# A change to a kernel

A Trainium2 kernel in Tile. Each change is traced through the code before it is run; then its result is given, and at the end why.

## The kernel

This version passes the check below. Parts that the changes do not touch are left out, as marked.

~~~python
import math
from contextlib import ExitStack
import concourse.bass as bass
import concourse.tile as tile
from concourse import mybir
from concourse.bass import ds
from concourse.masks import make_identity
from concourse._compat import with_exitstack
F32 = mybir.dt.float32
BF16 = mybir.dt.bfloat16
I32 = mybir.dt.int32
AF = mybir.ActivationFunctionType
ALU = mybir.AluOpType
AX = mybir.AxisListType
D = 256
H = 8
C = D // H
ED = 64
# ... lines 19 to 32 stand in the diff
    nc = tc.nc
    N = a["x"].shape[0]
    B = a["dst"].shape[0]
    NBLK = N // NB
    assert NBLK * NB == N
    PSUM = bass.MemoryType.PSUM
    dram = ctx.enter_context(tc.tile_pool(name="dram", bufs=1, space=bass.MemoryType.DRAM))
    const = ctx.enter_context(tc.tile_pool(name="const", bufs=1))
    kv_d = dram.tile([N, 2 * D], F32, name="kv_d")
    q_d = dram.tile([N + W, 5 * D // 2], F32, name="q_d")
    rn_d = dram.tile([N, 2 * D], F32, name="rn_d")
    at_d = dram.tile([N, D], F32, name="at_d")
    ident = const.tile([128, 128], F32, name="ident")
    make_identity(nc, ident)
    ident_h = const.tile([128, 128], BF16, name="ident_h")
    nc.vector.tensor_copy(ident_h, ident)
    eps = const.tile([128, 1], F32, name="eps")
    nc.vector.memset(eps, EPS)
    def layernorm(pool, dst, src, n):
        st = pool.tile([NB, n, 6], F32, name="ln_st")
        mv = pool.tile([NB, n, 2], F32, name="ln_mv")
        for j in range(n):
            nc.vector.bn_stats(st[:, j, :], src[:, j, :])
        for j in range(n):
            nc.vector.bn_aggr(mv[:, j, :], st[:, j, :])
        rs = pool.tile([NB, n], F32, name="ln_rs")
        nc.scalar.activation(rs, mv[:, :, 1], AF.Sqrt, bias=eps[:NB])
        nc.vector.reciprocal(rs, rs)
# ... lines 61 to 81 stand in the diff
            n = min(128, B - g * 128)
# ... lines 83 to 100 stand in the diff
            for t in range(T):
                tp = lkp.tile([128, 2, 128], F32, name="tp")
# ... lines 103 to 133 stand in the diff
        nc.vector.memset(ones, 1.0)
# ... lines 135 to 181 stand in the diff
        nc.vector.memset(zq, 0.0)
        nc.sync.dma_start(q_d[N : N + W, :], zq)
        for b in range(NBLK):
            rows = slice(b * NB, (b + 1) * NB)
            xt = p1.tile([NB, 1, D], F32, name="xt")
            nc.sync.dma_start(xt[:, 0, :], a["x"][rows, :])
            rn = p1.tile([NB, 2, D], F32, name="rn")
            layernorm(p1, rn[:, 1:2, :], xt, 1)
            tp = p1_tr.tile([128, 2, NB], F32, name="tp")
            for k in range(2):
                nc.tensor.transpose(tp[:, k, :], rn[:, 1, k * 128 : (k + 1) * 128], ident[:NB, :NB])
            xT = p1.tile([128, 2, NB], F32, name="xT")
            nc.scalar.copy(xT, tp)
            qs = p1_mm.tile([NB, 2 * D], F32, name="qs")
            kv = p1_mm.tile([NB, 2 * D], F32, name="kv")
            for ps, c0 in ((qs, 0), (kv, 2 * D)):
                for k in range(2):
                    nc.tensor.matmul(ps, xT[:, k, :], wp[:, k, c0 : c0 + 2 * D], start=(k == 0), stop=(k == 1))
            qt = p1.tile([NB, 5 * D // 2], F32, name="qt")
            nc.vector.scalar_tensor_tensor(qt[:, 0:D], qs[:, 0:D], scale, bp[:, 0:D], op0=ALU.mult, op1=ALU.add)
            nc.vector.tensor_tensor(rn[:, 0, :], qs[:, D:], bp[:, D : 2 * D], ALU.add)
            kvt = p1.tile([NB, 2 * D], F32, name="kvt")
            nc.vector.tensor_tensor(kvt, kv, bp[:, 2 * D :], ALU.add)
            q3 = qt[:, D:].bitcast(BF16)
            nc.scalar.copy(q3[:, 0:D], qt[:, 0:D])
            qr = p1.tile([NB, D], F32, name="qr")
            nc.gpsimd.tensor_tensor(qr, qt[:, 0:D], q3[:, 0:D], ALU.subtract)
            nc.scalar.copy(q3[:, D : 2 * D], qr)
            nc.gpsimd.tensor_tensor(q3[:, 2 * D :], qr, q3[:, D : 2 * D], ALU.subtract)
            nc.scalar.dma_start(q_d[rows, :], qt)
# ... lines 212 to 224 stand in the diff
        web = fc.tile([128, H // 2, 2 * C], F32, name="web")
        nc.vector.memset(web, 0.0)
        for i in range(2):
            nc.sync.dma_start(web[i * ED : (i + 1) * ED, :, i * C : (i + 1) * C],
                              a["weT"].rearrange("d (j i c) -> i d j c", i=2, c=C)[i])
        K = ED + H + W
        v1 = fc.tile([128, H], F32, name="v1")
        nc.gpsimd.iota(v1, pattern=[[1, H]], base=ED, channel_multiplier=-1, allow_small_or_imprecise_dtypes=True)
        nc.vector.tensor_scalar(v1, v1, 0.0, None, op0=ALU.is_equal)
# ... lines 234 to 253 stand in the diff
                tc.tile_pool(name="f_o", bufs=1, space=PSUM) as f_o, \
                tc.tile_pool(name="f_g", bufs=1, space=PSUM) as f_g:
# ... lines 256 to 354 stand in the diff
                if 0 <= i - 1 < B:
                    soft(i - 1)
                if 0 <= i - 2 < B:
                    gather(i - 2)
        with tc.tile_pool(name="fm", bufs=2) as fm, tc.tile_pool(name="fm_ps", bufs=2, space=PSUM) as fmp:
            for b in range(NBLK):
                A = fm.tile([NB, 2, H * PR], F32, name="A")
                for s in range(2):
                    nc.gpsimd.indirect_dma_start(out=A[:, s, :], out_offset=None, in_=part_d.rearrange("r h w -> r (h w)"),
                                                 in_offset=bass.IndirectOffsetOnAxis(ap=idp[:NB, b, s : s + 1], axis=0))
                A4 = A.rearrange("p s (h w) -> p s h w", w=PR)
                nm = fm.tile([NB, H], F32, name="nm")
                nc.vector.tensor_tensor(nm, A4[:, 0, :, PR - 1], A4[:, 1, :, PR - 1], ALU.min)
                w = fm.tile([NB, 2, H], F32, name="w")
                nc.vector.tensor_tensor(w, nm.rearrange("p (o h) -> p o h", o=1).to_broadcast([NB, 2, H]),
                                        A4[:, :, :, PR - 1], ALU.subtract)
                nc.scalar.activation(w, w, AF.Exp)
                ws = fm.tile([NB, 2, H], F32, name="ws")
                nc.vector.tensor_tensor(ws, w, A4[:, :, :, PR - 2], ALU.mult)
                den = fm.tile([NB, H], F32, name="den")
# ... lines 375 to 403 stand in the diff
        nodes = gen.tile([128, NBLK, 2], F32, name="nodes")
        with tc.tile_pool(name="rng", bufs=1) as rng, tc.tile_pool(name="rng_ps", bufs=1, space=PSUM) as rps:
            G = (B + 127) // 128
            FAR = float(2 * B + 2)
            dmin = rng.tile([128, G], F32, name="dmin")
            dmax = rng.tile([128, G], F32, name="dmax")
            nc.vector.memset(dmin, 1.0e9)
            nc.vector.memset(dmax, -1.0e9)
            for g in range(G):
                n = min(128, B - g * 128)
                dt = rng.tile([128, BE], I32, name="dt", bufs=2)
                nc.sync.dma_start(dt[:n], a["dst"][g * 128 : g * 128 + n, :])
                nc.vector.tensor_reduce(dmin[:n, g : g + 1], dt[:n], AX.X, ALU.min)
                nc.vector.tensor_reduce(dmax[:n, g : g + 1], dt[:n], AX.X, ALU.max)
            nc.gpsimd.iota(nodes[:, :, 0], pattern=[[NB, NBLK]], base=0, channel_multiplier=1,
                           allow_small_or_imprecise_dtypes=True)
            nc.gpsimd.iota(nodes[:, :, 1], pattern=[[NB, NBLK]], base=0, channel_multiplier=0,
                           allow_small_or_imprecise_dtypes=True)
            first = rng.tile([128, NBLK], F32, name="first")
            nc.vector.tensor_copy(first, nodes[:, :, 1])
            last = rng.tile([128, NBLK], F32, name="last")
            nc.vector.tensor_scalar(last, first, float(NB - 1), None, op0=ALU.add)
            num = rng.tile([128, G], F32, name="num")
            nc.gpsimd.iota(num, pattern=[[128, G]], base=0, channel_multiplier=1,
                           allow_small_or_imprecise_dtypes=True)
            num_f = rng.tile([128, G], F32, name="num_f")
            nc.vector.tensor_scalar(num_f, num, FAR, None, op0=ALU.subtract)
            num_1 = rng.tile([128, G], F32, name="num_1")
            nc.vector.tensor_scalar(num_1, num, 1.0, None, op0=ALU.add)
            lo = rng.tile([128, NBLK], F32, name="lo")
            hi = rng.tile([128, NBLK], F32, name="hi")
            nc.vector.memset(lo, FAR)
            nc.vector.memset(hi, 0.0)
            for g in range(G):
                gs = slice(g, g + 1)
                ge = rng.tile([128, NBLK], F32, name="ge", bufs=2)
                nc.vector.tensor_scalar(ge, last, dmin[:, gs], None, op0=ALU.is_ge)
                hit = rng.tile([128, NBLK], F32, name="hit", bufs=2)
# ... lines 442 to 447 left out
            for i, (v, op) in enumerate(((lo, ALU.min), (hi, ALU.max))):
                tp = rps.tile([NBLK, 128], F32, name="tp")
                nc.tensor.transpose(tp, v, ident)
                nc.vector.tensor_reduce(lh[:, i : i + 1], tp, AX.X, op)
            row = rng.tile([1, 2, NBLK], F32, name="row")
            for i in range(2):
                tp = rps.tile([1, NBLK], F32, name="tr")
# ... lines 455 to 459 left out
        with tc.tile_pool(name="p2c", bufs=1) as p2c, tc.tile_pool(name="p2l", bufs=2) as p2l, \
                tc.tile_pool(name="p2", bufs=2) as p2, \
                tc.tile_pool(name="ps_eq", bufs=2, space=PSUM) as ps_eq, \
                tc.tile_pool(name="ps_mx", bufs=2, space=PSUM) as ps_mx, \
                tc.tile_pool(name="ps_1", bufs=1, space=PSUM) as ps_1:
# ... lines 465 to 467 left out
            sf = p2c.tile([2 * H, H], F32, name="sf")
            nc.vector.tensor_tensor(sf, ident[: 2 * H, 0:H], ident[: 2 * H, H : 2 * H], ALU.add)
            nc.vector.tensor_copy(sel, sf.rearrange("p (h o) -> p h o", o=1).to_broadcast([2 * H, H, NB]))
            iota = p2c.tile([128, NB], F32, name="iota")
            nc.gpsimd.iota(iota, pattern=[[1, NB]], base=0, channel_multiplier=0,
                           allow_small_or_imprecise_dtypes=True)
# ... lines 474 to 478 left out
            with tc.For_i(0, NBLK, 1) as b:
# ... lines 480 to 486 left out
                def load(pipe, iv):
                    i = nc.s_assert_within(lo_b + iv, 0, B - 1)
                    sd = pipe.intermediate_tile([128, 2, T], I32, name="sd")
                    ea = pipe.intermediate_tile([128, T, ED], F32, name="ea")
                    dr = pipe.intermediate_tile([NB, BE], I32, name="dr")
                    kv = pipe.intermediate_tile([128, T, 2, D], F32, name="kv")
                    nc.sync.dma_start(sd, a["sd"][ds(i, 1)].rearrange("o p s t -> (o p) s t"))
                    nc.scalar.dma_start(dr, a["dst"][ds(i, 1), :].to_broadcast([NB, BE]))
                    nc.sync.dma_start(ea, a["edge"][ds(i, 1)].rearrange("o p t d -> (o p) t d"))
                    for t in range(T):
                        nc.gpsimd.indirect_dma_start(
                            out=kv[:, t].rearrange("p s d -> p (s d)"), out_offset=None, in_=kv_d,
                            in_offset=bass.IndirectOffsetOnAxis(ap=sd[:, 0, t : t + 1], axis=0))
                    return sd, ea, dr, kv
                def score(pipe, iv, loaded):
                    sd, ea, dr, kv = loaded
                    toN = pipe.intermediate_tile([NB, T, 128], F32, name="toN")
                    nc.vector.tensor_scalar(toN, dr.rearrange("n (e t) -> n t e", t=T), blk[:NB, 0:1], None,
                                            op0=ALU.is_equal)
                    off = pipe.intermediate_tile([NB, T * 128], BF16, name="off")
                    nc.vector.tensor_scalar(off, toN.rearrange("n t e -> n (t e)"), 1.0, -NEG,
                                            op0=ALU.subtract, op1=ALU.mult)
# ... lines 509 to 511 left out
                    nc.vector.tensor_tensor(
                        toE, ids.rearrange("p (o n) -> p o n", o=1).to_broadcast([128, T, NB]),
                        dc.rearrange("p (t o) -> p t o", o=1).to_broadcast([128, T, NB]), ALU.is_equal)
                    aT_ps = ps_1.tile([ED, T, 128], F32, name="aT_ps")
                    for t in range(T):
                        nc.tensor.transpose(aT_ps[:, t, :], ea[:, t, :], ident)
                    aT = p2.tile([ED, T, 128], F32, name="aT")
                    nc.scalar.copy(aT, aT_ps)
                    e_sb = p2.tile([128, T, D], F32, name="e_sb")
                    prod = p2.tile([128, T, D], F32, name="prod")
                    for t in range(T):
                        eq = ps_eq.tile([128, 2, D], F32, name="eq")
                        nc.tensor.matmul(eq[:, 0, :], aT[:, t, :], we, start=True, stop=True)
# ... lines 525 to 537 stand in the diff
                    split = p2.tile([128, T, 2, H], BF16, name="split")
                    nc.vector.tensor_copy(split[:, :, 0, :], al)
                    nc.vector.tensor_tensor(split[:, :, 1, :], al, split[:, :, 0, :], ALU.subtract)
                    alT_ps = ps_1.tile([2 * H, T, 128], BF16, name="alT_ps")
                    for t in range(T):
                        nc.tensor.transpose(alT_ps[:, t, :], split[:, t].rearrange("p s h -> p (s h)"), ident_h)
                    alT = p2.tile([2 * H, T * 128], BF16, name="alT")
                    nc.scalar.copy(alT, alT_ps.rearrange("p t e -> p (t e)"))
                    mn = p2.tile([NB, H], F32, name="mn")
                    for h in range(H):
# ... lines 548 to 550 left out
                        nc.vector.tensor_tensor_reduce(junk, mx, off, 1.0, m[:, h : h + 1], ALU.add, ALU.max,
# ... lines 552 to 554 left out
                    nc.scalar.activation(c, c, AF.Exp)
# ... lines 556 to 560 left out
                    nc.vector.tensor_tensor(sh, al, me, ALU.subtract)
                    wv = p2.tile([128, T * H, C + 1], F32, name="wv")
                    nc.scalar.activation(wv[:, :, C], sh.rearrange("p t h -> p (t h)"), AF.Exp)
                    nc.gpsimd.tensor_tensor(wv[:, :, 0:C], ve.rearrange("p t (h c) -> p (t h) c", c=C),
                                            wv[:, :, C : C + 1].to_broadcast([128, T * H, C]), ALU.mult)
                    ag = ps_1.tile([NB, H * (C + 1)], F32, name="ag")
# ... lines 567 to 569 left out
                    nc.vector.tensor_tensor(acc, acc, c.rearrange("p (h o) -> p h o", o=1)
                                            .to_broadcast([NB, H, C + 1]), ALU.mult)
                    nc.vector.tensor_tensor(acc, acc, ag.rearrange("p (h c) -> p h c", c=C + 1), ALU.add)
# ... lines 573 to 576 left out
                at = p2.tile([NB, H, C], F32, name="at")
# ... lines 578 to 586 left out
    with tc.tile_pool(name="p3c", bufs=1) as p3c, tc.tile_pool(name="p3", bufs=2) as p3, \
            tc.tile_pool(name="p3_tr", bufs=2, space=PSUM) as p3_tr, \
            tc.tile_pool(name="p3_mm", bufs=2, space=PSUM) as p3_mm, \
            tc.tile_pool(name="p3_tk", bufs=2, space=PSUM) as p3_tk, \
            tc.tile_pool(name="p3_ex", bufs=1, space=PSUM) as p3_ex:
# ... lines 592 to 612 left out
        rows_sb = p3c.tile([NB, a["rows"].shape[1]], F32, name="rows_sb")
        nc.sync.dma_start(rows_sb, a["rows"].to_broadcast([NB, a["rows"].shape[1]]))
        row = {n: rows_sb[:, i * D : (i + 1) * D] for i, n in enumerate(ROWS[:-1])}
# ... lines 616 to 626 left out
        for b0 in range(0, NBLK, 2):
            n = min(2, NBLK - b0)
            M = n * NB
# ... lines 630 to 636 left out
            at = p3.tile([NB, n, D], F32, name="at", tag="at")
# ... lines 638 to 661 left out
                tp = p3_tr.tile([128, 2, M], F32, name="tp", tag="tp")
# ... lines 663 to 745 left out
                e1 = p3.tile([128, M], F32, name="e1", tag="e1")
# ... lines 747 to 761 left out
def kernel(**inputs):
# ... lines 763 to 768 left out
    N, E = v["x"].shape[0], v["src"].shape[0]
    B = -(-E // BE)
# ... lines 771 to 774 left out
    edge = np.zeros((B * BE, ED), v["edge_attr_64"].dtype)
# ... lines 776 to 779 left out
    rows = {**gnn, **ffn, "wb1": wb[:D], "wb2": wb[D : 2 * D], "wb3": wb[2 * D :]}
# ... lines 781 to 807 left out
~~~

## The check

Each version is built for the chip and then run in the instruction-level simulator with its race detector on. The run must end, and the outputs must be finite and agree with the reference within bounds. A version can fail by a data race, a semaphore race, a deadlock, NaN or inf, wrong values, a read of memory that it has not written, or a refusal by the build. The simulator fills memory that was never written with NaN and refuses most reads of bytes that still belong to an earlier tile. Tile gives a tile its slot at its first write; tiles of one tag take their slots in the order in which the code first writes them, while other ready work may be reordered; a deadlock over slots is found when the kernel is built.

## Change 1, to the kernel above

~~~diff
--- before.py
+++ after.py
@@ -19,14 +19,15 @@
 FF = 4 * D
 NE = 4
 NB = 125
-T = 3
+T = 4
 BE = 128 * T
 NEG = -1.0e30
 EPS = 1e-5
-W = 16
-GB = 8
+W = 8
+GQ = 4
 XW = 2 * D + ED + H + W
-PR = 2 * C + ED + 2
+PR = C + ED + 2
+KV_COLUMNS = [(0, 0, 512), (512, 512, 128), (768, 640, 64), (640, 704, 128), (832, 832, 192)]
 ROWS = ["ln1_g", "ln1_b", "ln2_g", "ln2_b", "b2", "sb3", "wb1", "wb2", "wb3", "gb"]
 @with_exitstack
 def gnn_moe_layer(ctx: ExitStack, tc: tile.TileContext, a: dict, out: bass.AP):
@@ -61,21 +62,30 @@
         for j in range(n):
             nc.vector.tensor_scalar(dst[:, j, :], src[:, j, :], mv[:, j, 0:1], rs[:, j : j + 1],
                                     op0=ALU.subtract, op1=ALU.mult)
-    NG = (B + GB - 1) // GB
+    NT = B * T
+    NG = (B + GQ - 1) // GQ
     tab = ctx.enter_context(tc.tile_pool(name="tab", bufs=1))
-    srcT = tab.tile([128, T, B], I32, name="srcT")
+    srcT = tab.tile([128, B, T], I32, name="srcT")
     relT = tab.tile([128, B, T], F32, name="relT")
     idq = tab.tile([128, NG], I32, name="idq")
     idp = tab.tile([128, NBLK, 2], I32, name="idp")
     jcol = tab.tile([128, 1], F32, name="jcol")
     flag = tab.tile([1, 1], I32, name="flag")
-    rel_d = dram.tile([B, T * 128], BF16, name="rel_d")
+    rel_d = dram.tile([T, B, 128], BF16, name="rel_d")
     with tc.tile_pool(name="lk", bufs=1) as lk, tc.tile_pool(name="lk2", bufs=2) as lk2, \
             tc.tile_pool(name="lk_ps", bufs=2, space=PSUM) as lkp:
         G = (B + 127) // 128
-        F = lk.tile([128, NG * GB], F32, name="F")
-        L = lk.tile([128, NG * GB], F32, name="L")
-        nc.vector.memset(F, 0.0)
+        S = NT // NBLK
+        SLACK = 24
+        WIN = S + (NT - S * NBLK) + 2 * SLACK
+        PL = SLACK + 1
+        NP = PL + max(NT, S * (NBLK - 1) + WIN) + 1
+        F = lk.tile([128, NP], F32, name="F")
+        L = lk.tile([128, NP], F32, name="L")
+        for v in (F, L):
+            nc.vector.memset(v[:, :PL], -1.0)
+            nc.vector.memset(v[:, PL + NT :], 1.0e6)
+        Ft, Lt = F[:, PL : PL + NT], L[:, PL : PL + NT]
         dm = lk.tile([128, G, 2], F32, name="dm")
         nc.vector.memset(dm, 0.0)
         for g in range(G):
@@ -83,18 +93,17 @@
             gs = slice(g * 128, g * 128 + n)
             sdt = lk2.tile([128, 128, 2, T], I32, name="sdt")
             nc.sync.dma_start(sdt[:n], a["sd"][gs])
-            df = lk2.tile([128, 128, T], F32, name="df")
-            nc.vector.tensor_copy(df[:n], sdt[:n, :, 1, :])
+            df = lk2.tile([128, T, 128], F32, name="df")
+            flat = df.rearrange("b t e -> b (t e)")
+            nc.vector.tensor_copy(df[:n].rearrange("b t (p s) -> b (t p) s", s=T), sdt[:n, :, 1, :])
             sf = lk2.tile([128, T, 128], F32, name="sf")
-            nc.vector.tensor_copy(sf[:n], sdt[:n, :, 0, :].rearrange("b p t -> b t p"))
+            nc.vector.tensor_copy(sf[:n].rearrange("b t (p s) -> b (t p) s", s=T), sdt[:n, :, 0, :])
             rel = lk2.tile([128, T, 128], F32, name="rel")
-            nc.vector.tensor_scalar(rel[:n], df[:n].rearrange("b p t -> b t p"), df[:n, 0, 0:1], None,
-                                    op0=ALU.subtract)
-            relb = lk2.tile([128, T * 128], BF16, name="relb")
-            nc.vector.tensor_copy(relb[:n], rel[:n].rearrange("b t p -> b (t p)"))
-            nc.scalar.dma_start(rel_d[gs, :], relb[:n])
+            nc.vector.tensor_tensor(rel[:n], df[:n], df[:n, :, 0:1].to_broadcast([n, T, 128]), ALU.subtract)
+            relb = lk2.tile([128, T, 128], BF16, name="relb")
+            nc.vector.tensor_copy(relb[:n], rel[:n])
+            nc.scalar.dma_start(rel_d[:, gs, :].rearrange("t b e -> b t e"), relb[:n])
             dd = lk2.tile([128, T * 128 - 1], F32, name="dd")
-            flat = df.rearrange("b p t -> b (p t)")
             nc.vector.tensor_tensor(dd[:n], flat[:n, 1:], flat[:n, : T * 128 - 1], ALU.subtract)
             nc.vector.tensor_reduce(dm[:n, g, 0:1], dd[:n], AX.X, ALU.max)
             nc.vector.tensor_reduce(dm[:n, g, 1:2], dd[:n], AX.X, ALU.min)
@@ -103,31 +112,44 @@
                 nc.tensor.transpose(tp[:, 0, :n], rel[:n, t, :], ident[:n, :n])
                 nc.tensor.transpose(tp[:, 1, :n], sf[:n, t, :], ident[:n, :n])
                 nc.vector.tensor_copy(relT[:, gs, t], tp[:, 0, :n])
-                nc.vector.tensor_copy(srcT[:, t, gs], tp[:, 1, :n])
-            for v, e in ((F, flat[:n, 0:1]), (L, flat[:n, T * 128 - 1 : T * 128])):
-                eb = lk2.tile([128, 128], F32, name="eb")
-                nc.vector.tensor_copy(eb[:n], e.to_broadcast([n, 128]))
-                bc = lkp.tile([128, 128], F32, name="bc")
-                nc.tensor.matmul(bc[:, :n], eb[:n], ident[:n, :n], start=True, stop=True)
-                nc.vector.tensor_copy(v[:, gs], bc[:, :n])
-        bad = lk.tile([128, 8], F32, name="bad")
-        ext = lk.tile([128, 8], F32, name="ext")
-        d1 = lk.tile([128, B], F32, name="d1")
-        nc.vector.tensor_reduce(ext[:, 0:1], dm[:, :, 0], AX.X, ALU.max)
-        nc.vector.tensor_reduce(ext[:, 1:2], dm[:, :, 1], AX.X, ALU.min)
-        nc.vector.tensor_tensor(d1, L[:, :B], F[:, :B], ALU.subtract)
-        nc.vector.tensor_reduce(ext[:, 2:3], d1, AX.X, ALU.max)
-        nc.vector.tensor_tensor(d1[:, 1:], F[:, 1:B], L[:, : B - 1], ALU.subtract)
-        nc.vector.tensor_reduce(ext[:, 3:4], d1[:, 1:], AX.X, ALU.max)
-        nc.vector.tensor_reduce(ext[:, 4:5], d1[:, 1:], AX.X, ALU.min)
-        nc.vector.tensor_tensor(d1[:, 2:], F[:, 2:B], L[:, : B - 2], ALU.subtract)
-        nc.vector.tensor_reduce(ext[:, 5:6], d1[:, 2:], AX.X, ALU.min)
-        nc.vector.tensor_copy(ext[:, 6:7], F[:, 0:1])
-        nc.vector.tensor_copy(ext[:, 7:8], L[:, B - 1 : B])
-        for i, (op, v) in enumerate(((ALU.is_gt, 1.0), (ALU.is_lt, 0.0), (ALU.is_gt, W - 1.0), (ALU.is_gt, 1.0),
-                                     (ALU.is_lt, 0.0), (ALU.is_lt, 1.0), (ALU.not_equal, 0.0),
-                                     (ALU.is_lt, N - 1.0))):
-            nc.vector.tensor_scalar(bad[:, i : i + 1], ext[:, i : i + 1], v, None, op0=op)
+                nc.vector.tensor_copy(srcT[:, gs, t], tp[:, 1, :n])
+            for v, e in ((Ft, 0), (Lt, 127)):
+                for t in range(T):
+                    eb = lk2.tile([128, 128], F32, name="eb")
+                    nc.vector.tensor_copy(eb[:n], df[:n, t, e : e + 1].to_broadcast([n, 128]))
+                    bc = lkp.tile([128, 128], F32, name="bc")
+                    nc.tensor.matmul(bc[:, :n], eb[:n], ident[:n, :n], start=True, stop=True)
+                    nc.vector.tensor_copy(v.rearrange("p (b t) -> p b t", t=T)[:, gs, t], bc[:, :n])
+        def seen(v, off):
+            return bass.AP(v.tensor, v[:, off : off + 1].offset, [v.ap[0], (S, NBLK), (1, 1)])
+        d1 = lk.tile([128, NT], F32, name="d1")
+        nid = lk.tile([128, NBLK], F32, name="nid")
+        nc.gpsimd.iota(nid, pattern=[[NB, NBLK]], base=0, channel_multiplier=1, allow_small_or_imprecise_dtypes=True)
+        n0 = lk.tile([128, NBLK], F32, name="n0")
+        nc.gpsimd.iota(n0, pattern=[[NB, NBLK]], base=0, channel_multiplier=0, allow_small_or_imprecise_dtypes=True)
+        e1 = lk.tile([128, NBLK, 1], F32, name="e1")
+        nb3 = n0.rearrange("p (b o) -> p b o", o=1)
+        checks = (
+            (None, dm[:, :, 0], None, ALU.max, ALU.is_gt, 1.0),
+            (None, dm[:, :, 1], None, ALU.min, ALU.is_lt, 0.0),
+            (d1, Lt, Ft, ALU.max, ALU.is_gt, W - 1.0),
+            (d1[:, 1:], Ft[:, 1:], Lt[:, : NT - 1], ALU.max, ALU.is_gt, 1.0),
+            (d1[:, 1:], Ft[:, 1:], Lt[:, : NT - 1], ALU.min, ALU.is_lt, 0.0),
+            (d1[:, 2:], Ft[:, 2:], Lt[:, : NT - 2], ALU.min, ALU.is_lt, 1.0),
+            (None, Ft[:, 0:1], None, ALU.max, ALU.is_gt, 0.0),
+            (None, Ft[:, 0:1], None, ALU.min, ALU.is_lt, 0.0),
+            (None, Lt[:, NT - 1 :], None, ALU.min, ALU.is_lt, N - 1.0),
+            (e1, seen(L, 0), nb3, ALU.max, ALU.is_gt, -1.0),
+            (e1, seen(F, WIN + 1), nb3, ALU.min, ALU.is_lt, float(NB)),
+        )
+        bad = lk.tile([128, len(checks)], F32, name="bad")
+        ext = lk.tile([128, len(checks)], F32, name="ext")
+        for i, (d, u, v, red, op, lim) in enumerate(checks):
+            if v is not None:
+                nc.vector.tensor_tensor(d, u, v, ALU.subtract)
+                u = d
+            nc.vector.tensor_reduce(ext[:, i : i + 1], u, AX.XY if len(u.shape) > 2 else AX.X, red)
+            nc.vector.tensor_scalar(bad[:, i : i + 1], ext[:, i : i + 1], lim, None, op0=op)
         nbad = lk.tile([128, 1], F32, name="nbad")
         nc.vector.tensor_reduce(nbad, bad, AX.X, ALU.add)
         ones = lk.tile([128, 1], F32, name="ones")
@@ -135,47 +157,61 @@
         tot = lkp.tile([1, 1], F32, name="tot", bufs=1)
         nc.tensor.matmul(tot, nbad, ones, start=True, stop=True)
         nc.vector.tensor_scalar(flag, tot, 0.5, None, op0=ALU.is_lt)
-        pb = lk.tile([128, GB], F32, name="pb")
-        nc.gpsimd.iota(pb, pattern=[[-W, GB]], base=0, channel_multiplier=1, allow_small_or_imprecise_dtypes=True)
-        own = lk.tile([128, GB], F32, name="own")
+        pb = lk.tile([128, GQ * T], F32, name="pb")
+        nc.gpsimd.iota(pb, pattern=[[-W, GQ * T]], base=0, channel_multiplier=1, allow_small_or_imprecise_dtypes=True)
+        own = lk.tile([128, GQ * T], F32, name="own")
         nc.vector.tensor_scalar(own, pb, 0.0, None, op0=ALU.is_ge)
         nc.vector.scalar_tensor_tensor(own, pb, float(W), own, op0=ALU.is_lt, op1=ALU.mult)
         nc.vector.tensor_tensor(pb, pb, own, ALU.mult)
         nc.vector.tensor_reduce(jcol, pb, AX.X, ALU.add)
-        fo = lk.tile([128, NG, GB], F32, name="fo")
-        nc.vector.tensor_tensor(fo, F.rearrange("p (g b) -> p g b", b=GB),
-                                own.rearrange("p (o b) -> p o b", o=1).to_broadcast([128, NG, GB]), ALU.mult)
+        fp = lk.tile([128, NG * GQ * T], F32, name="fp")
+        nc.vector.memset(fp[:, NT:], 0.0)
+        nc.vector.tensor_copy(fp[:, :NT], Ft)
+        for q in range(GQ):
+            nc.vector.tensor_tensor(
+                fp.rearrange("p (g q t) -> p g q t", q=GQ, t=T)[:, :, q, :],
+                fp.rearrange("p (g q t) -> p g q t", q=GQ, t=T)[:, :, q, :],
+                own.rearrange("p (o t q) -> p o t q", o=1, q=GQ)[:, :, :, q].to_broadcast([128, NG, T]), ALU.mult)
         fq = lk.tile([128, NG], F32, name="fq")
-        nc.vector.tensor_reduce(fq, fo, AX.X, ALU.add)
+        nc.vector.tensor_reduce(fq, fp.rearrange("p (g s) -> p g s", s=GQ * T), AX.X, ALU.add)
         nc.vector.tensor_scalar(idq, fq, jcol[:, 0:1], None, op0=ALU.add)
-        step = lk.tile([128, B], F32, name="step")
-        nc.vector.tensor_tensor(step[:, 1:], F[:, : B - 1], F[:, 1:B], ALU.subtract)
-        nc.vector.tensor_scalar(step[:, 1:], step[:, 1:], float(W), None, op0=ALU.add)
-        nid = lk.tile([128, NBLK], F32, name="nid")
-        nc.gpsimd.iota(nid, pattern=[[NB, NBLK]], base=0, channel_multiplier=1, allow_small_or_imprecise_dtypes=True)
+        step = lk.tile([128, NP], F32, name="step")
+        cum = lk.tile([128, NP], F32, name="cum")
+        nc.vector.memset(step, 0.0)
+        nc.vector.memset(cum, 0.0)
+        nc.vector.tensor_tensor(step[:, PL + 1 : PL + NT], Ft[:, : NT - 1], Ft[:, 1:], ALU.subtract)
+        nc.vector.tensor_scalar(step[:, PL + 1 : PL + NT], step[:, PL + 1 : PL + NT], float(W), None, op0=ALU.add)
+        nc.gpsimd.iota(cum[:, PL : PL + NT], pattern=[[W, NT]], base=0, channel_multiplier=0,
+                       allow_small_or_imprecise_dtypes=True)
+        nc.vector.tensor_tensor(cum[:, PL : PL + NT], cum[:, PL : PL + NT], Ft, ALU.subtract)
+        def near(v, off):
+            return bass.AP(v.tensor, v[:, off : off + 1].offset, [v.ap[0], (S, NBLK), (1, WIN - 1)])
         rw = lk.tile([128, NBLK, 2], F32, name="rw")
-        for b in range(NBLK):
-            for i, (v, op) in enumerate(((L[:, : B - 1], ALU.is_lt), (F[:, 1:B], ALU.is_le))):
-                hit = lk2.tile([128, B - 1], F32, name="hit")
-                nc.vector.scalar_tensor_tensor(hit, v, nid[:, b : b + 1], step[:, 1:], op0=op, op1=ALU.mult)
-                nc.vector.tensor_reduce(rw[:, b, i : i + 1], hit, AX.X, ALU.add)
-        for i in range(2):
+        hit = lk.tile([128, NBLK, WIN - 1], F32, name="hit")
+        for i, (v, op) in enumerate(((near(L, 1), ALU.is_lt), (near(F, 2), ALU.is_le))):
+            nc.vector.tensor_tensor(hit, v, nid.rearrange("p (b o) -> p b o", o=1).to_broadcast([128, NBLK, WIN - 1]), op)
+            nc.vector.tensor_tensor(hit, hit, near(step, 2), ALU.mult)
+            nc.vector.tensor_reduce(rw[:, :, i], hit, AX.X, ALU.add)
             nc.vector.tensor_tensor(rw[:, :, i], rw[:, :, i], nid, ALU.add)
+            nc.vector.tensor_tensor(rw[:, :, i : i + 1], rw[:, :, i : i + 1], seen(cum, 1), ALU.add)
         one = lk.tile([128, NBLK], F32, name="one")
         nc.vector.tensor_tensor(one, rw[:, :, 0], rw[:, :, 1], ALU.is_equal)
         far = lk.tile([128, NBLK], F32, name="far")
-        nc.vector.tensor_scalar(far, rw[:, :, 1], -1.0, float(B * W), op0=ALU.mult, op1=ALU.add)
+        nc.vector.tensor_scalar(far, rw[:, :, 1], -1.0, float(NT * W), op0=ALU.mult, op1=ALU.add)
         nc.vector.tensor_tensor(far, far, one, ALU.mult)
         nc.vector.tensor_tensor(rw[:, :, 1], rw[:, :, 1], far, ALU.add)
-        nc.vector.tensor_scalar(idp, rw, 0.0, float(B * W), op0=ALU.max, op1=ALU.min)
+        nc.vector.tensor_scalar(idp, rw, 0.0, float(NT * W), op0=ALU.max, op1=ALU.min)
     is_sorted = nc.values_load(flag[0:1, 0:1], min_val=0, max_val=1)
     with tc.tile_pool(name="p1c", bufs=1) as p1c, tc.tile_pool(name="p1", bufs=3) as p1, \
             tc.tile_pool(name="p1_tr", bufs=2, space=PSUM) as p1_tr, \
             tc.tile_pool(name="p1_mm", bufs=2, space=PSUM) as p1_mm:
         wp = p1c.tile([128, 2, 4 * D], F32, name="wp")
-        nc.sync.dma_start(wp, a["wproj"].rearrange("(k p) n -> p k n", p=128))
+        wsrc = a["wproj"].rearrange("(k p) n -> p k n", p=128)
         bp = p1c.tile([NB, 4 * D], F32, name="bp")
-        nc.scalar.dma_start(bp, a["bproj"].to_broadcast([NB, 4 * D]))
+        bsrc = a["bproj"].to_broadcast([NB, 4 * D])
+        for c0, c1, n in KV_COLUMNS:
+            nc.sync.dma_start(wp[:, :, c1 : c1 + n], wsrc[:, :, c0 : c0 + n])
+            nc.scalar.dma_start(bp[:, c1 : c1 + n], bsrc[:, c0 : c0 + n])
         scale = 1.0 / math.sqrt(C)
         nc.vector.tensor_scalar(bp[:, 0:D], bp[:, 0:D], scale, None, op0=ALU.mult)
         zq = p1c.tile([W, 5 * D // 2], F32, name="zq")
@@ -212,13 +248,13 @@
             nc.sync.dma_start(rn_d[rows, :], rn.rearrange("p t d -> p (t d)"))
             nc.scalar.dma_start(kv_d[rows, :], kvt)
     def sorted_edges(ctx):
-        part_d = dram.tile([B * W + 1, H, PR], F32, name="part_d")
+        part_d = dram.tile([NT * W + 1, H, PR], F32, name="part_d")
         fc = ctx.enter_context(tc.tile_pool(name="fc", bufs=1))
         none = fc.tile([1, H, PR], F32, name="none")
         nc.vector.memset(none, 0.0)
         nc.vector.memset(none[:, :, PR - 1 : PR], -NEG)
-        nc.sync.dma_start(part_d[B * W : B * W + 1].rearrange("o h w -> o (h w)"), none.rearrange("o h w -> o (h w)"))
-        wez = fc.tile([128, H, ED], F32, name="wez")
+        nc.sync.dma_start(part_d[NT * W : NT * W + 1].rearrange("o h w -> o (h w)"), none.rearrange("o h w -> o (h w)"))
+        wez = fc.tile([128, H // 2, 2 * ED], F32, name="wez")
         nc.vector.memset(wez, 0.0)
         wst = fc.tile([ED, D], F32, name="wst")
         nc.sync.dma_start(wst, a["weT"])
@@ -234,20 +270,32 @@
         v2 = fc.tile([128, W], F32, name="v2")
         nc.gpsimd.iota(v2, pattern=[[1, W]], base=ED + H, channel_multiplier=-1, allow_small_or_imprecise_dtypes=True)
         nc.vector.tensor_scalar(v2, v2, 0.0, NEG, op0=ALU.is_equal, op1=ALU.mult)
-        i16 = fc.tile([128, W], F32, name="i16")
-        nc.gpsimd.iota(i16, pattern=[[1, W]], base=0, channel_multiplier=0, allow_small_or_imprecise_dtypes=True)
-        WS = [fc.tile([K, GB, H, W], F32, name=f"ws{i}") for i in range(2)]
+        iw = fc.tile([128, W], F32, name="iw")
+        nc.gpsimd.iota(iw, pattern=[[1, W]], base=0, channel_multiplier=0, allow_small_or_imprecise_dtypes=True)
+        WS = [fc.tile([K, T, GQ, H, W], F32, name=f"ws{i}") for i in range(2)]
         for ws in WS:
-            for b in range(GB):
-                nc.vector.tensor_tensor(ws[ED:K, b], v1[ED:K].rearrange("p (h o) -> p h o", o=1).to_broadcast([K - ED, H, W]),
+            for b in range(T * GQ):
+                nc.vector.tensor_tensor(ws[ED:K, b // GQ, b % GQ],
+                                        v1[ED:K].rearrange("p (h o) -> p h o", o=1).to_broadcast([K - ED, H, W]),
                                         v2[ED:K].rearrange("p (o w) -> p o w", o=1).to_broadcast([K - ED, H, W]), ALU.add)
+        hm = fc.tile([128, 4], F32, name="hm")
+        hv = fc.tile([128, 4, 4], F32, name="hv")
+        nc.gpsimd.iota(hv, pattern=[[-32, 4], [-W, 4]], base=0, channel_multiplier=1, allow_small_or_imprecise_dtypes=True)
+        hw = fc.tile([128, 4, 4], F32, name="hw")
+        nc.vector.tensor_scalar(hw, hv, 0.0, None, op0=ALU.is_ge)
+        nc.vector.tensor_scalar(hv, hv, float(W), None, op0=ALU.is_lt)
+        nc.vector.tensor_tensor(hw, hw, hv, ALU.mult)
+        nc.vector.tensor_reduce(hm, hw.rearrange("p g h -> p h g"), AX.X, ALU.add)
+        hmc = fc.tile([128, 4, C], F32, name="hmc")
+        nc.vector.tensor_copy(hmc, hm.rearrange("p (h o) -> p h o", o=1).to_broadcast([128, 4, C]))
         with tc.tile_pool(name="fw_ps", bufs=1, space=PSUM) as fwp:
             for k in range(2):
                 tp = fwp.tile([128, ED], F32, name="tp")
                 nc.tensor.transpose(tp, wst[:, k * 128 : (k + 1) * 128], ident[:ED, :ED])
                 for h in range(4):
-                    nc.vector.tensor_copy(wez[h * C : (h + 1) * C, 4 * k + h, :], tp[h * C : (h + 1) * C, :])
-        with tc.tile_pool(name="fg", bufs=2) as fg, tc.tile_pool(name="fx", bufs=6) as fx, \
+                    nc.vector.tensor_copy(wez[h * C : (h + 1) * C, 2 * k + h // 2, (h % 2) * ED : (h % 2 + 1) * ED],
+                                          tp[h * C : (h + 1) * C, :])
+        with tc.tile_pool(name="fg", bufs=2) as fg, tc.tile_pool(name="fx", bufs=5) as fx, \
                 tc.tile_pool(name="fw", bufs=3) as fw, \
                 tc.tile_pool(name="f_q", bufs=2, space=PSUM) as f_q, \
                 tc.tile_pool(name="f_m", bufs=4, space=PSUM) as f_m, \
@@ -256,99 +304,118 @@
             groups = {}
             state = {}
             def group(g):
-                n = min(GB, B - g * GB)
+                n = min(GQ, B - g * GQ)
                 qq = fg.tile([128, 5 * D // 2], F32, name="qq")
                 nc.gpsimd.indirect_dma_start(out=qq, out_offset=None, in_=q_d,
                                              in_offset=bass.IndirectOffsetOnAxis(ap=idq[:, g : g + 1], axis=0))
                 q3 = qq[:, D:].bitcast(BF16)
-                qw = fg.tile([3 * W, GB, D], BF16, name="qw")
-                for s in range(3):
-                    for b in range(GB):
-                        nc.sync.dma_start(qw[s * W : (s + 1) * W, b, :], q3[b * W : (b + 1) * W, s * D : (s + 1) * D])
-                rb = fg.tile([3 * W, GB * T * 128], BF16, name="rb")
-                nc.sync.dma_start(rb[:, : n * T * 128], rel_d[g * GB : g * GB + n, :].rearrange("(o b) e -> o (b e)", o=1)
-                                  .to_broadcast([3 * W, n * T * 128]))
-                oh = fg.tile([3 * W, GB * T * 128], BF16, name="oh")
-                nc.vector.tensor_scalar(oh[:, : n * T * 128], rb[:, : n * T * 128], jcol[: 3 * W], None, op0=ALU.is_equal)
+                qw = fg.tile([64, 2, GQ, D], BF16, name="qw")
+                for t in range(T):
+                    for s in range(3):
+                        for q in range(n):
+                            r0 = 32 * (t // 2) + s * W
+                            nc.sync.dma_start(qw[r0 : r0 + W, t % 2, q, :],
+                                              q3[32 * t + q * W : 32 * t + (q + 1) * W, s * D : (s + 1) * D])
+                rb = fg.tile([64, 2, GQ, 128], BF16, name="rb")
+                for t in range(T):
+                    nc.sync.dma_start(rb[32 * (t // 2) : 32 * (t // 2 + 1), t % 2, :n, :].rearrange("p q e -> p (q e)"),
+                                      rel_d[t, g * GQ : g * GQ + n, :].rearrange("(o q) e -> o (q e)", o=1)
+                                      .to_broadcast([32, n * 128]))
+                oh = fg.tile([64, 2, GQ, 128], BF16, name="oh")
+                nc.vector.tensor_scalar(oh[:, :, :n], rb[:, :, :n], jcol[:64], None, op0=ALU.is_equal)
                 tp = f_g.tile([128, 512], F32, name="gp", tag="gp")
                 for k in range(2):
                     nc.tensor.transpose(tp[:, k * 128 : (k + 1) * 128], qq[:, k * 128 : (k + 1) * 128], ident)
                 qT = fg.tile([128, 2, 128], F32, name="qT")
                 nc.scalar.copy(qT.rearrange("p k n -> p (k n)"), tp[:, 0:256])
                 ws = WS[g % 2]
-                for k in range(2):
-                    ps = f_g.tile([128, 512], F32, name="gp", tag="gp")
-                    for h in range(4):
-                        nc.tensor.matmul(ps[:ED, h * 128 : (h + 1) * 128], wez[:, 4 * k + h, :], qT[:, k, :],
-                                         start=True, stop=True)
-                    for h in range(4):
-                        nc.scalar.copy(ws[:ED, :, 4 * k + h, :],
-                                       ps[:ED, h * 128 : (h + 1) * 128].rearrange("d (b w) -> d b w", w=W))
+                ps = f_g.tile([128, 512], F32, name="gp", tag="gp")
+                for j in range(H // 2):
+                    nc.tensor.matmul(ps[:, j * 128 : (j + 1) * 128], wez[:, j, :], qT[:, j // 2, :], start=True, stop=True)
+                for j in range(H // 2):
+                    for i in range(2):
+                        nc.scalar.copy(ws[:ED, :, :, 2 * j + i, :].rearrange("d t q w -> d (t q) w"),
+                                       ps[i * ED : (i + 1) * ED, j * 128 : (j + 1) * 128].rearrange("d (b w) -> d b w", w=W))
                 groups[g] = (qw, oh, ws)
             def load(i):
-                X = fx.tile([128, T * XW + 2 * C + 128], F32, name="X")
-                X3 = X[:, : T * XW].rearrange("p (t w) -> p t w", w=XW)
+                X = fx.tile([128, T * XW], F32, name="X")
+                X3 = X.rearrange("p (t w) -> p t w", w=XW)
                 for t in range(T):
-                    nc.gpsimd.indirect_dma_start(out=X[:, t * XW : t * XW + 2 * D], out_offset=None, in_=kv_d,
-                                                 in_offset=bass.IndirectOffsetOnAxis(ap=srcT[:, t, i : i + 1], axis=0))
-                nc.sync.dma_start(X3[:, :, 2 * D : 2 * D + ED], a["edge"][i])
+                    nc.gpsimd.indirect_dma_start(out=X3[:, t, : 2 * D], out_offset=None, in_=kv_d,
+                                                 in_offset=bass.IndirectOffsetOnAxis(ap=srcT[:, i, t : t + 1], axis=0))
+                nc.sync.dma_start(X3[:, :, 2 * D : 2 * D + ED],
+                                  a["edge"][i].rearrange("(t p) s d -> (p s) t d", t=T))
                 state[i] = X, X3
             def score(i):
                 X, X3 = state[i]
-                qw, oh, ws = groups[i // GB]
-                b = i % GB
+                qw, oh, ws = groups[i // GQ]
+                q = i % GQ
                 nc.vector.tensor_tensor(
                     X3[:, :, XW - W :], relT[:, i, :].rearrange("p (t o) -> p t o", o=1).to_broadcast([128, T, W]),
-                    i16.rearrange("p (o w) -> p o w", o=1).to_broadcast([128, T, W]), ALU.not_equal)
+                    iw.rearrange("p (o w) -> p o w", o=1).to_broadcast([128, T, W]), ALU.not_equal)
                 prod = fw.tile([128, T, D], F32, name="prod")
-                for t0 in range(0, T, 2):
-                    n = min(2, T - t0)
-                    qg = f_q.tile([128, 2, D], F32, name="qg")
-                    for t in range(n):
-                        c = (b * T + t0 + t) * 128
-                        nc.tensor.matmul(qg[:, t, :], oh[:, c : c + 128], qw[:, b, :], start=True, stop=True)
-                    nc.vector.tensor_tensor(prod[:, t0 : t0 + n, :], qg[:, :n, :], X3[:, t0 : t0 + n, 0:D], ALU.mult)
+                qgs = [f_q.tile([128, 2, D], F32, name="qg") for _ in range(T // 2)]
+                for c in range(2):
+                    for u in range(T // 2):
+                        rows = slice(32 * u, 32 * u + 3 * W)
+                        nc.tensor.matmul(qgs[u][:, c, :], oh[rows, c, q, :], qw[rows, c, q, :], start=True, stop=True)
+                for u in range(T // 2):
+                    k = X3[:, 2 * u : 2 * u + 2, 0 : 2 * D - D // 2].rearrange("p t (s c) -> p t s c", s=2)[:, :, :, 0 : D // 2]
+                    nc.vector.tensor_tensor(prod[:, 2 * u : 2 * u + 2, :].rearrange("p t (s c) -> p t s c", s=2),
+                                            qgs[u].rearrange("p t (s c) -> p t s c", s=2), k, ALU.mult)
                 nc.vector.tensor_reduce(X3[:, :, 2 * D + ED : 2 * D + ED + H],
                                         prod.rearrange("p t (h c) -> p t h c", c=C), AX.X, ALU.add)
             def soft(i):
                 X, X3 = state[i]
-                qw, oh, ws = groups[i // GB]
-                b = i % GB
+                qw, oh, ws = groups[i // GQ]
+                q = i % GQ
                 xp = f_m.tile([128, T, 128], F32, name="m", tag="m")
                 for t in range(T):
                     nc.tensor.transpose(xp[:K, t, :], X3[:, t, 2 * D :], ident)
-                xT = fw.tile([K, T * 128], F32, name="xT")
-                nc.scalar.copy(xT, xp[:K].rearrange("p t e -> p (t e)"))
-                sp = f_m.tile([128, T * 128], F32, name="m", tag="m")
-                nc.tensor.matmul(sp, ws[:, b].rearrange("k h w -> k (h w)"), xT, start=True, stop=True)
-                os = fw.tile([128, PR], F32, name="os")
-                nc.vector.tensor_reduce(os[:, PR - 1 : PR], sp, AX.X, ALU.max, negate=True)
-                P = fw.tile([128, T * 128], F32, name="P")
-                nc.scalar.activation(P, sp, AF.Exp, bias=os[:, PR - 1 : PR], accum_out=os[:, PR - 2 : PR - 1])
+                xT = fw.tile([K, T, 128], F32, name="xT")
+                nc.scalar.copy(xT, xp[:K])
+                sp = f_m.tile([128, T // 2, 128], F32, name="m", tag="m")
+                for t in range(T):
+                    nc.tensor.matmul(sp[(t % 2) * 64 : (t % 2 + 1) * 64, t // 2, :], ws[:, t, q].rearrange("k h w -> k (h w)"),
+                                     xT[:, t, :], start=True, stop=True)
+                os = fw.tile([128, T // 2, PR], F32, name="os")
+                nc.vector.tensor_reduce(os[:, :, PR - 1], sp, AX.X, ALU.max, negate=True)
+                P = fw.tile([128, T // 2, 128], F32, name="P")
+                for u in range(T // 2):
+                    nc.scalar.activation(P[:, u, :], sp[:, u, :], AF.Exp, bias=os[:, u, PR - 1 : PR],
+                                         accum_out=os[:, u, PR - 2 : PR - 1])
                 state[i] = X, X3, os, P
             def gather(i):
                 X, X3, os, P = state[i]
-                pp = f_m.tile([128, T, 128], F32, name="m", tag="m")
+                pp = f_m.tile([128, T // 2, 128], F32, name="m", tag="m")
+                for u in range(T // 2):
+                    nc.tensor.transpose(pp[:, u, :], P[:, u, :], ident)
+                pT = fw.tile([128, T // 2, 128], F32, name="pT")
+                nc.scalar.copy(pT, pp)
+                op = f_o.tile([128, T // 2, 4 * C + ED], F32, name="o")
+                for u in range(T // 2):
+                    for r in range(4):
+                        t, half = 2 * u + r // 2, r % 2
+                        c0, cs = ((2, 3), (6, 1))[half]
+                        v = X3[:, t, c0 * 64 : c0 * 64 + 64]
+                        va = bass.AP(v.tensor, v.offset, [v.ap[0], (cs * 64, 3), (1, 64)])
+                        nc.tensor.matmul(op[32 * r : 32 * (r + 1), u, :].rearrange("p (s c) -> p s c", s=3),
+                                         pT[:, u, 32 * r : 32 * (r + 1)], va, start=True, stop=True)
+                ov = fw.tile([128, T // 2, 4, C], F32, name="ov")
+                nc.vector.tensor_tensor(ov, op[:, :, : 4 * C].rearrange("p u (h c) -> p u h c", c=C),
+                                        hmc.rearrange("p (o h) c -> p o h c", o=1).to_broadcast([128, T // 2, 4, C]), ALU.mult)
+                nc.vector.tensor_reduce(os[:, :, 0:C], ov.rearrange("p u h c -> p u c h"), AX.X, ALU.add)
+                nc.scalar.copy(os[:, :, C : C + ED], op[:, :, 4 * C :])
                 for t in range(T):
-                    nc.tensor.transpose(pp[:, t, :], P[:, t * 128 : (t + 1) * 128], ident)
-                pT = fw.tile([128, T, 128], F32, name="pT")
-                nc.scalar.copy(pT, pp)
-                op = f_o.tile([128, 2 * C + ED], F32, name="o")
-                for t in range(T):
-                    for j in range(H // 2):
-                        v = X[:, t * XW + D + j * 2 * C : t * XW + D + (j + 1) * 2 * C]
-                        va = bass.AP(v.tensor, v.offset, [v.ap[0], (D - j * 2 * C, 2), (1, 2 * C)])
-                        nc.tensor.matmul(op[j * 2 * W : (j + 1) * 2 * W, :].rearrange("p (s c) -> p s c", s=2),
-                                         pT[:, t, j * 2 * W : (j + 1) * 2 * W], va,
-                                         start=(t == 0), stop=(t == T - 1))
-                nc.vector.tensor_copy(os[:, : 2 * C + ED], op)
-                nc.sync.dma_start(part_d[i * W : (i + 1) * W].rearrange("n h w -> h n w"), os)
+                    r0 = (i * T + t) * W
+                    nc.sync.dma_start(part_d[r0 : r0 + W].rearrange("n h w -> h n w"),
+                                      os[(t % 2) * 64 : (t % 2 + 1) * 64, t // 2, :])
                 del state[i]
-            AHEAD = 4
+            AHEAD = 3
             for i in range(-AHEAD, B + 2):
                 if i + AHEAD < B:
-                    if (i + AHEAD) % GB == 0:
-                        group((i + AHEAD) // GB)
+                    if (i + AHEAD) % GQ == 0:
+                        group((i + AHEAD) // GQ)
                     load(i + AHEAD)
                 if 0 <= i < B:
                     score(i)
@@ -375,29 +442,25 @@
                 nc.vector.scalar_tensor_tensor(den, ws[:, 0], 1e-16, ws[:, 1], op0=ALU.add, op1=ALU.add)
                 nc.vector.reciprocal(den, den)
                 nc.vector.tensor_tensor(w, w, den.rearrange("p (o h) -> p o h", o=1).to_broadcast([NB, 2, H]), ALU.mult)
-                ov = fm.tile([NB, 2, D], F32, name="ov")
-                oa = fm.tile([NB, 2, H * ED], F32, name="oa")
+                ov = fm.tile([NB, 2, H, C], F32, name="ov")
+                oa = fm.tile([NB, 2, H, ED], F32, name="oa")
                 for s in range(2):
-                    v = A[:, s, :]
-                    vv = bass.AP(v.tensor, v.offset, [v.ap[0], (2 * PR, H // 2), (PR + C, 2), (1, C)])
-                    nc.vector.tensor_tensor(ov[:, s].rearrange("p (j i c) -> p j i c", i=2, c=C), vv,
-                                            w[:, s].rearrange("p (j i o) -> p j i o", i=2, o=1)
-                                            .to_broadcast([NB, H // 2, 2, C]), ALU.mult)
-                    nc.vector.tensor_tensor(oa[:, s].rearrange("p (h d) -> p h d", d=ED), A4[:, s, :, 2 * C : 2 * C + ED],
-                                            w[:, s].rearrange("p (h o) -> p h o", o=1).to_broadcast([NB, H, ED]), ALU.mult)
+                    for v, c0, n in ((ov, 0, C), (oa, C, ED)):
+                        nc.vector.tensor_tensor(v[:, s], A4[:, s, :, c0 : c0 + n], w[:, s].rearrange("p (h o) -> p h o", o=1)
+                                                .to_broadcast([NB, H, n]), ALU.mult)
                 nc.gpsimd.tensor_tensor(oa[:, 0], oa[:, 0], oa[:, 1], ALU.add)
                 nc.gpsimd.tensor_tensor(ov[:, 0], ov[:, 0], ov[:, 1], ALU.add)
                 tp = fmp.tile([128, H // 2, NB], F32, name="tp")
                 for j in range(H // 2):
-                    nc.tensor.transpose(tp[:, j, :], oa[:, 0, j * 128 : (j + 1) * 128], ident[:NB, :NB])
+                    nc.tensor.transpose(tp[:, j, :], oa[:, 0, 2 * j : 2 * j + 2].rearrange("p h d -> p (h d)"), ident[:NB, :NB])
                 oT = fm.tile([128, H // 2, NB], F32, name="oT")
                 nc.scalar.copy(oT, tp)
                 ps = fmp.tile([NB, D], F32, name="ps")
                 for j in range(H // 2):
                     nc.tensor.matmul(ps[:, j * 2 * C : (j + 1) * 2 * C], oT[:, j, :], web[:, j, :], start=True, stop=True)
-                at = fm.tile([NB, D], F32, name="at")
-                nc.vector.tensor_tensor(at, ps, ov[:, 0], ALU.add)
-                nc.sync.dma_start(at_d[b * NB : (b + 1) * NB, :], at)
+                at = fm.tile([NB, H, C], F32, name="at")
+                nc.vector.tensor_tensor(at, ps.rearrange("p (h c) -> p h c", c=C), ov[:, 0], ALU.add)
+                nc.sync.dma_start(at_d[b * NB : (b + 1) * NB, :], at.rearrange("p h c -> p (h c)"))
     def any_edges(ctx):
         gen = ctx.enter_context(tc.tile_pool(name="gen", bufs=1))
         bounds = gen.tile([1, 2, NBLK], I32, name="bounds")
@@ -525,13 +588,19 @@
                         nc.tensor.matmul(eq[:, 1, :], toN[:, t, :], qb, start=True, stop=True)
                         nc.scalar.copy(e_sb[:, t, :], eq[:, 0, :])
                         ke = p2.tile([128, D], F32, name="ke")
-                        nc.vector.tensor_tensor(ke, kv[:, t, 0, :], e_sb[:, t, :], ALU.add)
+                        kt = kv[:, t].rearrange("p s d -> p (s d)")[:, 0 : 3 * D // 2]
+                        nc.vector.tensor_tensor(ke.rearrange("p (s c) -> p s c", s=2),
+                                                kt.rearrange("p (s c) -> p s c", s=2)[:, :, 0 : D // 2],
+                                                e_sb[:, t, :].rearrange("p (s c) -> p s c", s=2), ALU.add)
                         nc.vector.tensor_tensor(prod[:, t, :], eq[:, 1, :], ke, ALU.mult)
                     al = pipe.intermediate_tile([128, T, H], F32, name="al")
                     nc.vector.tensor_reduce(al.rearrange("p t h -> p (t h)"),
                                             prod.rearrange("p t (h c) -> p (t h) c", c=C), AX.X, ALU.add)
                     ve = pipe.intermediate_tile([128, T, D], F32, name="ve")
-                    nc.gpsimd.tensor_tensor(ve, kv[:, :, 1, :], e_sb, ALU.add)
+                    kvf = kv.rearrange("p t s d -> p t (s d)")
+                    for i, v0, n in ((2, 0, 64), (5, 64, 64), (6, 128, 128)):
+                        nc.gpsimd.tensor_tensor(ve[:, :, v0 : v0 + n], kvf[:, :, i * 64 : i * 64 + n],
+                                                e_sb[:, :, v0 : v0 + n], ALU.add)
                     return toN, off, toE, al, ve
                 def attend(pipe, iv, scored):
                     toN, off, toE, al, ve = scored
~~~

### Trace

1. The hunks, in order.
- Constants: `T`=4, `BE`=512, `W`=8, `GQ`=4, `XW`=592, `PR`=98, new `KV_COLUMNS`.
- `srcT`, `rel_d` re-laid; `F`, `L` padded to `NP`.
- `df`, `sf`, `rel` become four runs of 128 edges.
- `Ft`, `Lt` per run; `seen`, eleven checks.
- `own`, `fp`, `idq`, `step`, `cum`, `near`, `hit`, `idp`; `wp`, `bp` loaded in pieces.
- `part_d`, `wez` shapes.
- `WS`, `hm`, `hmc`, the `wez` fill; `fx` bufs 5.
- `group`, `load`, `score`, `soft`, `gather`; `AHEAD`=3.
- Merge: `ov`, `oa`, `at` shapes.
- General path: k and v columns.

2. Edge order. `"b t (p s) -> b (t p) s"` puts source row r, slot s at flat position 4r+s. Row 33, slot 2 gives 134, which is run 1, element 6. The edge load `"(t p) s d -> (p s) t d"` sends row 33 (t=1, p=1), s=2 to partition 6, t=1. `relT[:, gs, t]`, `srcT[:, gs, t]` and `srcT[:, i, t : t + 1]` use the same pair.

3. Are the kv columns consistent? After `KV_COLUMNS` a `kv_d` row holds k heads 0-3 at 0:128, v 0-1 at 128:192, k 4-7 at 192:320 and v 2-7 at 320:512. The five destinations tile 0:1024 without a gap.
- `0 : 2 * D - D // 2` is 0:384; split by 192 and cut to 128 it yields 0:128 and 192:320, all of k.
- `va` half 0 (`c0`=2, `cs`=3) reads 128, 320, 512: v 0-1, v 2-3, edge.
- Half 1 (6, 1) reads 384, 448, 512. The last byte read for t=3 is column 575 of 592.
- The general path's `(2, 0, 64), (5, 64, 64), (6, 128, 128)` read 128:192, 320:384, 384:512, which is v in order.

4. Windows. Run j sits at position 25+j. For node block b the window starts at j0 = S·b−24. `near(L, 1)` starts at j0, `near(F, 2)` and `near(step, 2)` at j0+1, and `seen(cum, 1)` is 8·j0−F[j0]. Summing `step` up to j gives 8j−F[j]; adding `nid` gives the `part_d` row. For b=0 `cum` is the memset 0, steps begin at run 1, and F[0]=0 is checked. Can the last window overrun? The highest read is S(NBLK−1)+WIN+1, and `NP` is at least 25 beyond it. Both pads of `F` and `L` are memset, and `step`, `cum` are memset whole. `seen(L, 0)` demands L[j0−1] < n0, and `seen(F, WIN + 1)` demands F ≥ n0+125 past the window, otherwise `flag` is 0.

5. `idq`. `own[p, j]` is 1 for j = p//8 over 16 columns, so `jcol` = p mod 8. `"(o t q)"` makes j = 4t+q, so partition 32t+8q+w, which matches `q3[32 * t + q * W : ...]` and `"d t q w -> d (t q) w"`. An index reaches F+7, inside N+8 rows for F ≤ N; the host padding value of `dst` is left out. `nc.vector.memset(fp[:, NT:], 0.0)` has zero width when B is a multiple of 4. B is not printed and the Trainium skill does not say what an empty operand does, so this point stays open.

6. Unwritten bytes in `group`? `qw` receives rows 0:24 and 32:56 for q<n, and `score` reads `slice(32 * u, 32 * u + 3 * W)`, exactly those. `rb` gets 32 partitions per t, so all 64 × 2 for `:n`. In a short last group q = i % 4 stays below n. `wez[.., 2k + h//2, (h%2)*64..]` places head 4k+h = 2j+i on output partitions 64i, the ones the `ws` copy reads; the four matmuls fill `ps` on all 128 partitions and 512 columns. That copy moves partitions 64:128 to 0:64, each operand starting on a quadrant with its partitions taken from dim 0.

7. PSUM. Banks: `f_q` 2 + `f_m` 4 + `f_o` 1 + `f_g` 1 = 8. `xp` is 4·128·4 = 2048 B, exactly a bank; `op` is 2·192·4 = 1536 B. The `score` matmuls alternate row tiles 0 and 32. The Trainium skill, PSUM — Partial Sum Buffer, says different row tiles may not write one bank at once. `qgs = [f_q.tile(...) for _ in range(T // 2)]` gives each row tile its own live tile and bank, and a slot is handed on only after the VectorE product has read it. `sp` and `op` are written by column tiles at partitions 0/64 and 0/32/64/96, which that page allows, each with `start=True, stop=True`. A later start clears bits, not data, and nothing accumulates. `op` is read by VectorE and ScalarE within one tile, a pair that Tile serializes by bank. No GpSimd operand lies in PSUM, and each `tensor_tensor` has at most one PSUM input.

8. Head selection. An `sp` partition is 64(t%2)+8h+w, so quadrant r holds run 2u+r//2, heads 4(r%2) to 4(r%2)+3. `hv` = p−32g−8h lies in [0, 8) once per partition, so `hm[p, h]` picks (p mod 32)//8. `os` columns: 0:32 by the reduce, 32:96 by the copy, 96 by `accum_out`, 97 by the max. All 98 precede the four DMAs, which cover `part_d` rows 8(4i+t) onward; row NT·8 is `none`. A slot without edges sees every score near −1e30 and exp(0), which is finite. The merge reads 0:32 and 32:96 to match.

9. Slots. At i=2, `load(5)` is traced while X0 to X4 hold all five `fx` slots, and `gather(0)` comes later in the text. Is that a cycle? `gather(0)` needs `P`, `pp`, `pT`, `op`, none of which depends on X5, so Tile can issue it first and X0's release feeds `load(5)`. The same holds on every later trip. `group(2)` runs at i=5 and rewrites `WS[0]`; its last reader `soft(3)` was traced at i=4, and `score(3)` freed `qw`, `oh` at i=3. At most three "m" tiles per trip share four slots, and `os` lives two trips in three bufs.

10. Space. `fx` is 5 × 9472 = 47,360 B, `fg` about 23 KiB, `WS` 8 KiB, far from the limit. The `lk` total depends on B and N and cannot be formed. In the general path `aT_ps` grows to 2048 B, one bank; the shapes of `mx` and `me` are left out.

11. Weighing. No step led to a fault: indices, written ranges, banks and slots all close on printed lines. Open are the host padding value of `dst`, the possibly empty `fp` memset, the `lk` total and the unseen general-path shapes; the last three would surface at build. The riskiest new access is the pair of row-tiled matmuls into `qgs[u]`, closed by the line that allocates one `qg` tile per u. The version is expected to pass.

Verdict before the run: it passes the check (chance of passing: 68 in 100).

### Result

The version passed the check. It also gave the right result on a Trainium2 chip.

## Why change 1 passed

A near version failed with a data race:

~~~text
PsumBankConflict: PSUM bank conflict (core 0): PE WRITE(qg_2528) and the earlier PE WRITE(qg_2528) both use PSUM bank 0, partitions 0-31, and nothing orders them: the earlier instruction is PE instruction #381 and engine PE is only synchronized with PE instructions through #375. PSUM collision: two Tensor Engine matmuls from different row tiles (stationary operands at SBUF partitions 0 and 32, tiling mode 32x128) write the same PSUM bank quadrant (partitions 0-127 and 0-127) without ordering. The PE array runs different row tiles of one tiling mode concurrently; on trn2 this is NRT error 1004 (PSUM_COLLISION) at 4 or more fp32 columns per matmul and silently wrong sums at 1-2 columns.
[cut]
~~~

From that version to this one:

~~~diff
--- before.py
+++ after.py
@@ -310,17 +310,18 @@
                                              in_offset=bass.IndirectOffsetOnAxis(ap=idq[:, g : g + 1], axis=0))
                 q3 = qq[:, D:].bitcast(BF16)
-                qw = fg.tile([128, GQ, D], BF16, name="qw")
+                qw = fg.tile([64, 2, GQ, D], BF16, name="qw")
                 for t in range(T):
                     for s in range(3):
                         for q in range(n):
-                            nc.sync.dma_start(qw[32 * t + s * W : 32 * t + (s + 1) * W, q, :],
+                            r0 = 32 * (t // 2) + s * W
+                            nc.sync.dma_start(qw[r0 : r0 + W, t % 2, q, :],
                                               q3[32 * t + q * W : 32 * t + (q + 1) * W, s * D : (s + 1) * D])
-                rb = fg.tile([128, GQ, 128], BF16, name="rb")
+                rb = fg.tile([64, 2, GQ, 128], BF16, name="rb")
                 for t in range(T):
-                    nc.sync.dma_start(rb[32 * t : 32 * (t + 1), :n, :].rearrange("p q e -> p (q e)"),
+                    nc.sync.dma_start(rb[32 * (t // 2) : 32 * (t // 2 + 1), t % 2, :n, :].rearrange("p q e -> p (q e)"),
                                       rel_d[t, g * GQ : g * GQ + n, :].rearrange("(o q) e -> o (q e)", o=1)
                                       .to_broadcast([32, n * 128]))
-                oh = fg.tile([128, GQ, 128], BF16, name="oh")
-                nc.vector.tensor_scalar(oh[:, :n], rb[:, :n], jcol, None, op0=ALU.is_equal)
+                oh = fg.tile([64, 2, GQ, 128], BF16, name="oh")
+                nc.vector.tensor_scalar(oh[:, :, :n], rb[:, :, :n], jcol[:64], None, op0=ALU.is_equal)
                 tp = f_g.tile([128, 512], F32, name="gp", tag="gp")
                 for k in range(2):
@@ -355,7 +356,8 @@
                 prod = fw.tile([128, T, D], F32, name="prod")
                 qgs = [f_q.tile([128, 2, D], F32, name="qg") for _ in range(T // 2)]
-                for t in range(T):
-                    rows = slice(32 * t, 32 * t + 3 * W)
-                    nc.tensor.matmul(qgs[t // 2][:, t % 2, :], oh[rows, q, :], qw[rows, q, :], start=True, stop=True)
+                for c in range(2):
+                    for u in range(T // 2):
+                        rows = slice(32 * u, 32 * u + 3 * W)
+                        nc.tensor.matmul(qgs[u][:, c, :], oh[rows, c, q, :], qw[rows, c, q, :], start=True, stop=True)
                 for u in range(T // 2):
                     k = X3[:, 2 * u : 2 * u + 2, 0 : 2 * D - D // 2].rearrange("p t (s c) -> p t s c", s=2)[:, :, :, 0 : D // 2]
~~~

The weakest place is the group of four matmuls in `score` that write `qgs`. The Trainium skill, PSUM — Partial Sum Buffer, states the rule: different row tiles may not write one PSUM bank at the same time, and the hardware leaves the ordering to software. The message says the same.

In the near version `rows = slice(32 * t, 32 * t + 3 * W)` gave each run its own row tile, while the output was `qgs[t // 2][:, t % 2, :]`. Runs 0 and 1 had stationary operands at partitions 0 and 32, and both wrote `qgs[0]`, which is 2·256·4 = 2048 B, one bank. That is the pair reported on `qg_2528`, with operands "at SBUF partitions 0 and 32". Queue order on TensorE did not separate them.

The passing version re-lays `qw`, `rb` and `oh` as `[64, 2, GQ, ...]`, with `r0 = 32 * (t // 2) + s * W` and `t % 2` in the free dimension. Then `rows = slice(32 * u, 32 * u + 3 * W)` and `qgs[u][:, c, :]` share the index `u`: row tile 0 writes only `qgs[0]` and row tile 32 only `qgs[1]`. The passing kernel before the change had one row tile here, `oh[:, c : c + 128]` from partition 0.

The trace in hindsight. Step 7 decided it: it named the row-tile rule and saw each row tile hold its own `qg` tile. Step 11 credits only the allocation line, which the near version has too; what closes the risk is that `rows` and `qgs[u]` use the same `u`.

Step 10 holds in "`fg` about 23 KiB": per buffer 2560 + 4096 + 2048 + 2048 + 1024 = 11,776 B, times 2 is 23,552 B, so the figure stands exactly. 

Steps 5 and 10 left open the possibly empty `fp` memset, the `lk` total and the left-out shapes of `mx` and `me`; the build accepted them for these inputs. An empty memset may be not run, since B is not printed.

To carry over. When a change packs small-K matmuls onto different 32-partition row tiles, list for each matmul its stationary start partition and its output PSUM tile, and check that no bank is written from two row tiles without an ordering. Allocating several PSUM tiles is not enough if two row tiles of one tiling mode still write the same bank quadrant without an ordering.
